# A change to a kernel

A Trainium2 kernel in Tile for eight cores. Each change is traced through the code before it is run; then its result is given, and at the end why.

## The inputs

From the reference program:

~~~python
kernel_name = 'mk_hybrid_d1_jaxref_r8_28cec6'
~~~

The reference program's inputs, by name, type and shape, before any split over the cores:

~~~text
L0_attn_a_x: bfloat16 [4, 512, 256]
L0_attn_a_w_y: bfloat16 [256, 256]
L0_attn_a_b_y: bfloat16 [256]
L0_attn_a_w_x: bfloat16 [256, 256]
L0_attn_a_b_x: bfloat16 [256]
L0_attn_a_conv_w: bfloat16 [4, 256]
L0_attn_a_conv_b: bfloat16 [256]
L0_attn_a_a_param: bfloat16 [256]
L0_attn_a_w_ig: bfloat16 [256, 256]
L0_attn_a_b_ig: bfloat16 [256]
L0_attn_a_w_ag: bfloat16 [256, 256]
L0_attn_a_b_ag: bfloat16 [256]
L0_attn_a_w_out: bfloat16 [256, 256]
L0_attn_a_b_out: bfloat16 [256]
L0_attn_b_wq: bfloat16 [256, 256]
L0_attn_b_wk: bfloat16 [256, 256]
L0_attn_b_wv: bfloat16 [256, 256]
L0_attn_b_tau: bfloat16 [1]
L0_attn_b_nu: bfloat16 [1]
L0_ffn_gate_w: bfloat16 [16, 256]
L0_ffn_w1: bfloat16 [16, 256, 176]
L0_ffn_w2: bfloat16 [16, 176, 256]
L0_ffn_sw1: bfloat16 [1, 256, 176]
L0_ffn_sw2: bfloat16 [1, 176, 256]
~~~

## The kernel

This version passes the check below.

~~~python
from concourse import mybir, bass
from concourse.libnrt import (
    PhysicalAddress,
    get_dma_mask_from_physical,
    logical_to_physical_core_id,
    TRN2_NUM_CORES_PER_NODE as NODE,
)
from concourse.masks import make_identity
ACT = mybir.ActivationFunctionType
ALU = mybir.AluOpType
AX = mybir.AxisListType
F32 = mybir.dt.float32
BF = mybir.dt.bfloat16
ALL = [list(range(8))]
EPS = 1e-5
def input_shard_spec():
    return {
        "L0_attn_a_x": (("core_a", "core_b"), "hbm", None),
        "L0_attn_b_wq": ("hbm", None),
        "L0_attn_b_wk": ("hbm", None),
        "L0_attn_b_wv": ("hbm", None),
    }
_PHYS = {}
def _phys(node_id):
    if node_id not in _PHYS:
        _PHYS[node_id] = [logical_to_physical_core_id(l, node_id, trn_type="TRN2") for l in range(NODE)]
    return _PHYS[node_id]
def arms(tc):
    for arm in tc.SwitchCoreId([mybir.EngineType.Pool], n=2 * NODE):
        phys = _phys(arm.node_id_4 & 1)
        l = phys.index(arm.pa.phys)
        first = l - l % 8
        yield l % 8, arm.pa.phys, phys[first:first + 8]
def mask_of(src, dst, n, taken=0):
    free = get_dma_mask_from_physical(src, dst) & ~taken
    es = [e for e in range(16) if free >> e & 1][:n]
    assert len(es) == n
    return sum(1 << e for e in es)
def transfer(out, in_, dst, mask, sem):
    pa = PhysicalAddress.from_phys(dst)
    return bass.RemoteDMATransfer(
        dma_engine_mask=mask,
        srcs=[in_],
        dsts=[bass.Dst(out, rid=pa.rid, pnc=pa.pnc, write_sem=sem)],
    )
def kernel(tc, ins, outs):
    nc = tc.nc
    A = lambda n: ins["L0_attn_a_" + n]
    B = lambda n: ins["L0_attn_b_" + n]
    Fn = lambda n: ins["L0_ffn_" + n]
    out = outs[0]
    V, S, G, T = nc.vector, nc.scalar, nc.gpsimd, nc.tensor
    import contextlib
    with contextlib.ExitStack() as es:
        cst = es.enter_context(tc.sbuf_pool(name="cst", bufs=1))
        wk_ = es.enter_context(tc.sbuf_pool(name="wrk", bufs=2))
        ps = es.enter_context(tc.psum_pool(name="ps", bufs=2))
        ET = mybir.EngineType
        es.enter_context(tc.manual_schedule(engines={ET.Activation, ET.DVE, ET.PE, ET.Pool}))
        def tl(shape, dt, name):
            return cst.tile(shape, dt, name=name)
        def big(name="big"):
            return ps.tile([128, 1024], F32, tag="big", name=name)
        def sm(name="sm"):
            return ps.tile([128, 512], F32, tag="sm", name=name)
        def smb(name="smb"):
            return ps.tile([128, 1024], BF, tag="sm", name=name)
        def acc(name="acc"):
            return ps.tile([128, 1024], F32, tag="acc", name=name, bufs=1)
        V_ = lambda ap: ap.rearrange("p (q c) -> p c q", c=2)
        x0 = tl([128, 2, 256], BF, "x0")
        nc.sync.dma_start(out=x0[:], in_=A("x")[0].rearrange("(b p) d -> p b d", p=128))
        wx = tl([128, 2, 256], BF, "wx")
        nc.scalar.dma_start(out=wx[:], in_=A("w_x")[:, :].rearrange("(p c) l -> p c l", c=2))
        vecs = tl([128, 4, 2], BF, "vecs")
        def ldvec(i, n):
            nc.sync.dma_start(out=vecs[:, i, :], in_=A(n)[:].rearrange("(p c) -> p c", c=2))
        ldvec(0, "a_param")
        cwb = tl([128, 4, 256], BF, "cwb")
        nc.scalar.dma_start(out=cwb[:], in_=A("conv_w")[:, :].partition_broadcast(128))
        wy = tl([128, 2, 256], BF, "wy")
        nc.sync.dma_start(out=wy[:], in_=A("w_y")[:, :].rearrange("(p c) l -> p c l", c=2))
        cw4 = tl([4, 256], BF, "cw4")
        bxb = tl([4, 256], BF, "bxb")
        brow = tl([5, 256], BF, "brow")
        nc.sync.dma_start(out=cw4[:], in_=A("conv_w")[:, :])
        nc.sync.dma_start(out=bxb[:], in_=A("b_x")[:].partition_broadcast(4))
        ldvec(3, "b_y")
        wig = tl([128, 2, 256], BF, "wig")
        wag = tl([128, 2, 256], BF, "wag")
        nc.sync.dma_start(out=wag[:], in_=A("w_ag")[:, :].rearrange("(p c) l -> p c l", c=2))
        nc.sync.dma_start(out=brow[4:5, :], in_=A("conv_b")[:].partition_broadcast(1))
        ldvec(1, "b_ag")
        ldvec(2, "b_ig")
        nc.sync.dma_start(out=wig[:], in_=A("w_ig")[:, :].rearrange("(p c) l -> p c l", c=2))
        gw = tl([16, 256], BF, "gw")
        nc.sync.dma_start(out=gw[:], in_=Fn("gate_w")[:, :])
        wo = tl([128, 2, 256], BF, "wo")
        nc.sync.dma_start(out=wo[:], in_=A("w_out")[:, :].rearrange("(p c) l -> p c l", c=2))
        bo = tl([1, 256], BF, "bo")
        nc.sync.dma_start(out=bo[:], in_=A("b_out")[:].partition_broadcast(1))
        wqkv = tl([128, 3, 256], BF, "wqkv")
        for i, n in enumerate(["wq", "wk"]):
            for j in range(2):
                nc.sync.dma_start(out=wqkv[64 * j:64 * j + 64, i, :], in_=B(n)[:, :].rearrange("(g i r) d -> i g r d", g=2, i=2)[j])
        nc.sync.dma_start(out=wqkv[:, 2, :], in_=B("wv")[:, :])
        w1 = tl([128, 17, 2, 176], BF, "w1")
        w1d = Fn("w1")
        for q in range(2):
            nc.sync.dma_start(out=w1[:, 8 * q:8 * q + 8], in_=w1d[8 * q:8 * q + 8].rearrange("e (p c) h -> p e c h", c=2))
        nc.sync.dma_start(out=w1[:, 16], in_=Fn("sw1")[0].rearrange("(p c) h -> p c h", c=2))
        tn = tl([128, 2], BF, "tn")
        nc.sync.dma_start(out=tn[:, 0:1], in_=B("tau")[:].partition_broadcast(128))
        nc.sync.dma_start(out=tn[:, 1:2], in_=B("nu")[:].partition_broadcast(128))
        w2 = tl([128, 24, 256], BF, "w2")
        w2d = Fn("w2")
        nc.sync.dma_start(out=w2[:, 22, :], in_=Fn("sw2")[0, 0:128, :])
        nc.sync.dma_start(out=w2[0:48, 23, :], in_=Fn("sw2")[0, 128:176, :])
        for g in range(4):
            for q in range(4):
                nc.sync.dma_start(out=w2[32 * q:32 * q + 32, 5 * g:5 * g + 5, :], in_=w2d[4 * g + q, 0:160, :].rearrange("(c r) d -> r c d", r=32))
        for q in range(8):
            nc.sync.dma_start(out=w2[16 * q:16 * q + 16, 20:22, :], in_=w2d[:, 160:176, :].rearrange("(i q) p d -> q p i d", q=8)[q])
        fin = tl([128, 8, 2, 256], BF, "fin")
        nc.sync.dma_start(out=fin[:].rearrange("p r b d -> p r (b d)"), in_=A("x")[0].rearrange("(p b) d -> p (b d)", p=128).unsqueeze(1).to_broadcast([128, 8, 512]))
        S.preload_act_table_set("natural_log_exp_and_others")
        wrm = tl([128, 512], BF, "wrm")
        V.memset(wrm[:], 0.0)
        hsrc = tl([128, 2], F32, "hsrc")
        V.memset(hsrc[:, 0:1], 1.0)
        V.memset(hsrc[:, 1:2], 0.0)
        epst = tl([128, 1], F32, "epst")
        V.memset(epst[:], EPS)
        one23 = tl([128, 1], F32, "one23")
        V.memset(one23[:], 1.0 + 2.0 ** -23)
        lnh = tl([128, 1], F32, "lnh")
        V.memset(lnh[:], float(-0.6931471805599453))
        tiny = tl([128, 1], F32, "tiny")
        V.memset(tiny[:], 2.0 ** -63)
        e8 = tl([128, 1], F32, "e8")
        V.memset(e8[:], 1e-8)
        z256 = tl([128, 256], F32, "z256")
        V.memset(z256[:], 0.0)
        hsnd = tl([128, 2, 2], F32, "hsnd")
        V.memset(hsnd[:, 1], 0.0)
        hal = tl([128, 2, 2, 3], BF, "hal")
        V.memset(hal[:, 1], 0.0)
        gs8 = tl([128, 2, 8], F32, "gs8")
        V.memset(gs8[:, :, 4:8], -9.0)
        ident = tl([128, 128], BF, "ident")
        make_identity(nc, ident[:])
        def warm(n, rhs=None):
            wps = sm("wps")
            for _ in range(n):
                r = wrm[:] if rhs is None else rhs
                T.matmul(out=wps[:, 0:r.shape[1]], lhsT=wrm[:, 0:128], rhs=r, start=True, stop=True)
        warm(11)
        hm = tl([128, 1], F32, "hm")
        with tc.collective(replica_groups=ALL, shared_outs=[hm[:]], sems=1, alternate_barrier_sems=True) as cc:
            for r, me, chip in arms(tc):
                cc.remote_dma_fused([transfer(hm[:], hsrc[:, r % 2:r % 2 + 1], chip[r ^ 1], mask_of(me, chip[r ^ 1], 4), cc.sems[0].sem)])
            mrow = tl([5, 256], BF, "mrow")
            G.memset(mrow[:], 1.0)
            G.affine_select(out=mrow[:, 0:3], in_=mrow[:, 0:3], pattern=[[1, 3]], compare_op=ALU.is_ge, fill=0.0, base=-3, channel_multiplier=1)
            ones = tl([1, 128], BF, "ones")
            G.memset(ones[:], 1.0)
            cc.wait_inc(cc.sems[0], 4, acquire=[hm[:]])
        def stats2(xin, st, mv):
            for b in range(2):
                V.bn_stats(out=st[:, b, :], in_=xin[:, b, :])
            for b in range(2):
                V.bn_aggr(out=mv[:, b, :], in_=st[:, b, :])
        def stats(xin, b, st, mv):
            V.bn_stats(out=st[:, b, :], in_=xin[:, b, :])
            V.bn_aggr(out=mv[:, b, :], in_=st[:, b, :])
        def rstd(mv, rs, sl):
            S.activation(out=rs[:, sl], in_=mv[:, sl, 1], func=ACT.Ln, bias=epst[:])
            S.activation(out=rs[:, sl], in_=rs[:, sl], func=ACT.Exp, scale=-0.5)
        def center(xin, xn, mv, rs, b):
            V.tensor_scalar(out=xn[:, b, :], in0=xin[:, b, :], scalar1=mv[:, b, 0:1], scalar2=rs[:, b:b + 1], op0=ALU.subtract, op1=ALU.mult)
        def lnt():
            return (wk_.tile([128, 2, 6], F32, name="st"), wk_.tile([128, 2, 2], F32, name="mv"),
                    wk_.tile([128, 2], F32, name="rs"), wk_.tile([128, 2, 256], BF, name="xn"))
        def transpose_b(xn, pt, b):
            for c in range(2):
                T.transpose(out=pt[:, c * 256 + b * 128:c * 256 + (b + 1) * 128], in_=V_(xn[:, b, :])[:, c], identity=ident[:])
        ptv = lambda pt: pt[:, 0:512].rearrange("p (c b t) -> p c b t", c=2, b=2)
        st, mv, rs, xn = lnt()
        stats2(x0, st, mv)
        ap_ = vecs[:, 0, :]
        spa = tl([128, 2], F32, "spa")
        rstd(mv, rs, slice(0, 2))
        S.activation(out=spa[:], in_=ap_, func=ACT.Abs)
        S.activation(out=spa[:], in_=spa[:], func=ACT.Exp, scale=-1.0)
        S.activation(out=spa[:], in_=spa[:], func=ACT.Ln, bias=1.0)
        S.preload_act_table_set("gelu_and_others")
        wk = tl([128, 2, 4, 256], BF, "wk")
        def wkk(k):
            V.tensor_tensor(out=wk[:, :, k, :], in0=wx[:], in1=cwb[:, k:k + 1, :].to_broadcast([128, 2, 256]), op=ALU.mult)
        xT = tl([128, 2, 260], BF, "xT")
        center(x0, xn, mv, rs, 1)
        center(x0, xn, mv, rs, 0)
        pt = smb("pt")
        transpose_b(xn, pt, 1)
        transpose_b(xn, pt, 0)
        wkk(3)
        V.tensor_copy(out=hal[:, 0], in_=ptv(pt)[:, :, 1, 125:128])
        hin = tl([128, 2, 3], BF, "hin")
        h5 = tl([128, 1], F32, "h5")
        with tc.collective(replica_groups=ALL, shared_outs=[hin[:]], sems=1, alternate_barrier_sems=True) as cc:
            for r, me, chip in arms(tc):
                cc.remote_dma_fused([transfer(hin[:], hal[:, r % 2], chip[r ^ 1], mask_of(me, chip[r ^ 1], 4), cc.sems[0].sem)])
            G.tensor_tensor(out=brow[0:4, :], in0=cw4[:], in1=bxb[:], op=ALU.mult)
            G.tensor_scalar(out=mrow[:, 0:3], in0=mrow[:, 0:3], scalar1=hm[0:5, 0:1], scalar2=None, op0=ALU.max)
            G.tensor_scalar(out=h5[:], in0=hm[:], scalar1=-0.5, scalar2=0.5, op0=ALU.mult, op1=ALU.add)
            cc.wait_inc(cc.sems[0], 4, acquire=[hin[:]])
        tri = tl([128, 128], BF, "tri")
        G.memset(tri[:], 1.0)
        G.affine_select(out=tri[:], in_=tri[:], pattern=[[1, 128]], compare_op=ALU.is_ge, fill=0.0, base=0, channel_multiplier=-1)
        qkv = tl([128, 4, 24, 32], BF, "qkv")
        G.memset(qkv[:, :, :, 16:32], 0.0)
        G.memset(qkv[:, :, 8:16, 16:18], 1.0)
        G.memset(qkv[:, :, 16:24, 16], 1.0)
        cbx = tl([128, 2, 4, 32], BF, "cbx")
        G.memset(cbx[:], 0.0)
        w1p = tl([128, 2, 22, 128], BF, "w1p")
        def pack(copy, g):
            for c in range(2):
                copy(out=w1p[:, c, 5 * g:5 * g + 5, :].rearrange("p k (q r) -> p k q r", r=32), in_=w1[:, 4 * g:4 * g + 4, c, 0:160].rearrange("p q (k r) -> p k q r", r=32))
        pack(G.tensor_copy, 0)
        pack(G.tensor_copy, 1)
        V.tensor_copy(out=xT[:, :, 131:259], in_=ptv(pt)[:, :, 1])
        V.tensor_copy(out=xT[:, :, 3:131], in_=ptv(pt)[:, :, 0])
        for k in (2, 1, 0):
            wkk(k)
        byf = tl([128, 2], F32, "byf")
        V.tensor_copy(out=byf[:], in_=vecs[:, 3, :])
        V.tensor_copy(out=xT[:, :, 0:3], in_=hin[:])
        spm = tl([128, 2], F32, "spm")
        c2 = tl([128, 2], F32, "c2")
        hb = tl([128, 2, 2], F32, "hb")
        V.tensor_scalar(out=hb[:], in0=vecs[:, 1:3, :], scalar1=0.5, scalar2=None, op0=ALU.mult)
        V.tensor_scalar(out=spm[:], in0=ap_, scalar1=0.0, scalar2=None, op0=ALU.max)
        V.tensor_tensor(out=c2[:], in0=spa[:], in1=spm[:], op=ALU.add)
        V.tensor_scalar(out=c2[:], in0=c2[:], scalar1=-4.0, scalar2=None, op0=ALU.mult)
        warm(4, wk[:, 0, 3, :])
        py = sm("py")
        pc = big("pc")
        pcm = [pc[:, 0:256], pc[:, 512:768]]
        def tap(m, k):
            for c in range(2):
                T.matmul(out=pcm[m], lhsT=V_(wk[:, c, k, :])[:, m], rhs=xT[:, c, k:k + 256], start=(k == 3 and c == 0), stop=False)
        for m in range(2):
            tap(m, 3)
        for m in range(2):
            for c in range(2):
                T.matmul(out=py[:, m * 256:(m + 1) * 256], lhsT=V_(wy[:, c, :])[:, m], rhs=xT[:, c, 3:259], start=c == 0, stop=c == 1)
        for m in range(2):
            for k in (2, 1, 0):
                tap(m, k)
            T.matmul(out=pcm[m], lhsT=V_(brow[:])[:, m], rhs=mrow[:], start=False, stop=True)
        yg = tl([128, 2, 256], BF, "yg")
        for m in range(2):
            S.activation(out=yg[:, m, :], in_=py[:, m * 256:(m + 1) * 256], func=ACT.Gelu, bias=byf[:, m:m + 1])
        S.preload_act_table_set("exp_and_others")
        cv = tl([128, 2, 256], BF, "cv")
        for m in range(2):
            V.tensor_copy(out=cv[:, m], in_=pcm[m])
        pa = big("pa")
        th = tl([128, 2, 256], F32, "th")
        tx = tl([128, 2, 256], F32, "tx")
        warm(3, wk[:, 0, 0, :])
        for g, w in ((0, wag), (1, wig)):
            for m in range(2):
                for c in range(2):
                    T.matmul(out=pa[:, g * 512 + m * 256:g * 512 + (m + 1) * 256], lhsT=V_(w[:, c, :])[:, m], rhs=cv[:, c, :], start=c == 0, stop=c == 1)
        a = tl([128, 2, 256], F32, "a")
        a2 = tl([128, 2, 256], F32, "a2")
        mu = tl([128, 2, 256], F32, "mu")
        nx = tl([128, 2, 256], F32, "nx")
        hh = tl([128, 2, 256], F32, "hh")
        ca = tl([128, 2, 256], F32, "ca")
        hy = tl([128, 2, 256], BF, "hy")
        cy = tl([128, 2, 256], BF, "cy")
        for m in range(2):
            S.activation(out=th[:, m, :], in_=pa[:, m * 256:(m + 1) * 256], func=ACT.Tanh, bias=hb[:, 0, m:m + 1], scale=0.5)
        for m in range(2):
            S.activation(out=a[:, m, :], in_=th[:, m, :], func=ACT.Exp, bias=c2[:, m:m + 1], scale=c2[:, m:m + 1])
        for m in range(2):
            S.activation(out=tx[:, m, :], in_=pa[:, 512 + m * 256:512 + (m + 1) * 256], func=ACT.Tanh, bias=hb[:, 1, m:m + 1], scale=0.5)
        S.preload_act_table_set("natural_log_exp_and_others")
        for m in range(2):
            V.tensor_tensor(out=a2[:, m, :], in0=a[:, m, :], in1=a[:, m, :], op=ALU.mult)
        for m in range(2):
            S.activation(out=mu[:, m], in_=a2[:, m], func=ACT.Ln, bias=one23[:], scale=-1.0)
            S.activation(out=mu[:, m], in_=mu[:, m], func=ACT.Exp, scale=0.5, bias=lnh[:])
        for m in range(2):
            V.scalar_tensor_tensor(out=nx[:, m], in0=tx[:, m], scalar=1.0, in1=cv[:, m], op0=ALU.add, op1=ALU.mult)
        for m in range(2):
            V.tensor_tensor_scan(out=ca[:, m, :], data0=a[:, m, :], data1=z256[:], initial=1.0, op0=ALU.mult, op1=ALU.add)
        for m in range(2):
            V.tensor_scalar(out=mu[:, m, 0:1], in0=mu[:, m, 0:1], scalar1=h5[:, 0:1], scalar2=None, op0=ALU.max)
            V.tensor_tensor(out=nx[:, m], in0=nx[:, m], in1=mu[:, m], op=ALU.mult)
            V.tensor_tensor_scan(out=hh[:, m, :], data0=a[:, m, :], data1=nx[:, m, :], initial=0.0, op0=ALU.mult, op1=ALU.add)
        V.tensor_copy(out=hsnd[:, 0], in_=hh[:, :, 255])
        h0 = tl([128, 2], F32, "h0")
        with tc.collective(replica_groups=ALL, shared_outs=[h0[:]], sems=1, alternate_barrier_sems=True) as cc:
            for r, me, chip in arms(tc):
                cc.remote_dma_fused([transfer(h0[:], hsnd[:, r % 2], chip[r ^ 1], mask_of(me, chip[r ^ 1], 4), cc.sems[0].sem)])
            cc.wait_inc(cc.sems[0], 4, acquire=[h0[:]])
        V.tensor_tensor(out=hy[:, 0], in0=hh[:, 0], in1=yg[:, 0], op=ALU.mult)
        V.tensor_tensor(out=hy[:, 1], in0=hh[:, 1], in1=yg[:, 1], op=ALU.mult)
        V.tensor_tensor(out=cy[:], in0=ca[:], in1=yg[:], op=ALU.mult)
        wo2 = tl([128, 2, 256], BF, "wo2")
        for c in range(2):
            V.tensor_scalar(out=wo2[:, c, :], in0=wo[:, c, :], scalar1=h0[:, c:c + 1], scalar2=None, op0=ALU.mult)
        gwT = tl([128, 2, 16], BF, "gwT")
        wT = tl([128, 2, 384], BF, "wT")
        pg = smb("pg")
        for c in range(2):
            T.transpose(out=pg[:, c * 16:(c + 1) * 16], in_=V_(gw[:])[:, c], identity=ident[0:16, 0:16])
        pw = smb("pw")
        for i in range(3):
            for c in range(2):
                T.transpose(out=pw[:, c * 384 + i * 128:c * 384 + (i + 1) * 128], in_=V_(wqkv[:, i, :])[:, c], identity=ident[:])
        warm(19)
        S.copy(out=gwT[:], in_=pg[:, 0:32].rearrange("p (c e) -> p c e", c=2))
        for c in range(2):
            S.copy(out=w1p[:, c, 20:22, :].rearrange("p k (q r) -> p (k q) r", r=16), in_=w1[:, 0:16, c, 160:176])
        pack(S.copy, 2)
        pack(S.copy, 3)
        S.copy(out=wT[:], in_=pw[:, 0:768].rearrange("p (c e) -> p c e", c=2))
        x1 = tl([128, 2, 256], F32, "x1")
        po = acc("po")
        for b in range(2):
            o = po[:, 512 * b:512 * b + 256]
            T.matmul(out=o, lhsT=ones[:], rhs=bo[:], start=True, stop=False)
            for c in range(2):
                T.matmul(out=o, lhsT=hy[:, c, b * 128:(b + 1) * 128], rhs=wo[:, c, :], start=False, stop=False)
        for b in range(2):
            for c in range(2):
                T.matmul(out=po[:, 512 * b:512 * b + 256], lhsT=cy[:, c, b * 128:(b + 1) * 128], rhs=wo2[:, c, :], start=False, stop=c == 1)
        warm(14, cy[:, 0, :])
        ln = lnt()
        for b in range(2):
            V.tensor_tensor(out=x1[:, b, :], in0=po[:, 512 * b:512 * b + 256], in1=x0[:, b, :], op=ALU.add)
        stats2(x1, ln[0], ln[1])
        tnf = tl([128, 2], F32, "tnf")
        ntau = tl([128, 1], F32, "ntau")
        V.tensor_copy(out=tnf[:], in_=tn[:])
        V.tensor_scalar(out=ntau[:], in0=tnf[:, 0:1], scalar1=-1.0, scalar2=None, op0=ALU.mult)
        V.tensor_tensor(out=ntau[:], in0=ntau[:], in1=tnf[:, 0:1], op=ALU.min)
        MASKS = [[i] * 32 for i in range(4)] + [[4 + 2 * i] * 16 + [5 + 2 * i] * 16 for i in range(2)]
        ORD = [23, 22] + list(range(22))
        def w1chunk(ch, c):
            if ch < 22:
                return w1p[:, c, ch, :]
            return w1[:, 16, c, 0:128] if ch == 22 else w1[:, 16, c, 128:176]
        cbt = tl([128, 6, 256], BF, "cbt")
        hid = tl([128, 24, 256], BF, "hid")
        def moe(xin, ln, emit):
            st, mv, rs, xn = ln
            rstd(mv, rs, slice(0, 2))
            S.preload_act_table_set("silu_and_others")
            center(xin, xn, mv, rs, 0)
            center(xin, xn, mv, rs, 1)
            pt = smb("pt")
            transpose_b(xn, pt, 0)
            transpose_b(xn, pt, 1)
            xt = wk_.tile([128, 2, 256], BF, name="xt")
            V.tensor_copy(out=xt[:], in_=pt[:, 0:512].rearrange("p (c t) -> p c t", c=2))
            pg = sm("pgate")
            for b in range(2):
                for c in range(2):
                    T.matmul(out=pg[:, b * 16:(b + 1) * 16], lhsT=xt[:, c, b * 128:(b + 1) * 128], rhs=gwT[:, c, :], start=c == 0, stop=c == 1)
            s = wk_.tile([128, 2, 16], F32, name="s")
            S.activation(out=s[:], in_=pg[:, 0:32].rearrange("p (b e) -> p b e", b=2), func=ACT.Tanh, scale=0.5)
            def up(q):
                pw = big("pw1")
                for j in range(4):
                    ch = ORD[q * 4 + j]
                    n = 48 if ch == 23 else 128
                    for c in range(2):
                        T.matmul(out=pw[0:n, j * 256:(j + 1) * 256], lhsT=w1chunk(ch, c), rhs=xt[:, c, :], start=c == 0, stop=c == 1)
                if q > 0:
                    S.activation(out=hid[:, q * 4:q * 4 + 4, :], in_=pw[:].rearrange("p (j t) -> p j t", j=4), func=ACT.Silu)
                else:
                    S.activation(out=hid[0:48, 0, :], in_=pw[0:48, 0:256], func=ACT.Silu)
                    S.activation(out=hid[:, 1:4, :], in_=pw[:, 256:1024].rearrange("p (j t) -> p j t", j=3), func=ACT.Silu)
            sv = s[:].rearrange("p b (g i j) -> p (b g) i j", i=2, j=2)
            mx = wk_.tile([128, 8, 2], F32, name="mx")
            sp = wk_.tile([128, 8, 2], F32, name="sp")
            t1 = wk_.tile([128, 8], F32, name="t1")
            t2 = wk_.tile([128, 8], F32, name="t2")
            tp = wk_.tile([128, 2, 16], F32, name="tp")
            g8 = wk_.tile([128, 2, 8], F32, name="g8")
            m8 = wk_.tile([128, 2, 8], F32, name="m8")
            dn = wk_.tile([128, 2], F32, name="dn")
            cbm = wk_.tile([128, 2, 16], F32, name="cbm")
            V.tensor_tensor(out=mx[:], in0=sv[:, :, :, 0], in1=sv[:, :, :, 1], op=ALU.max)
            V.tensor_tensor(out=sp[:], in0=sv[:, :, :, 0], in1=sv[:, :, :, 1], op=ALU.add)
            V.tensor_scalar(out=tp[:], in0=s[:], scalar1=1.0, scalar2=None, op0=ALU.add)
            V.tensor_tensor(out=t1[:], in0=mx[:, :, 0], in1=mx[:, :, 1], op=ALU.add)
            V.tensor_tensor(out=t2[:], in0=sp[:, :, 0], in1=sp[:, :, 1], op=ALU.max)
            V.tensor_tensor(out=gs8[:, :, 0:4], in0=t1[:].rearrange("p (b g) -> p b g", b=2), in1=t2[:].rearrange("p (b g) -> p b g", b=2), op=ALU.max)
            for b in range(2):
                V.max(out=g8[:, b, :], in_=gs8[:, b, :])
            for b in range(2):
                V.scalar_tensor_tensor(out=tp[:, b, :].rearrange("p (g i) -> p g i", g=4), in0=gs8[:, b, 0:4].unsqueeze(2).to_broadcast([128, 4, 4]), scalar=g8[:, b, 1:2],
                                       in1=tp[:, b, :].rearrange("p (g i) -> p g i", g=4), op0=ALU.is_ge, op1=ALU.mult)
            for b in range(2):
                V.max(out=m8[:, b, :], in_=tp[:, b, :])
            V.scalar_tensor_tensor(out=dn[:], in0=m8[:, :, 0], scalar=2e-20, in1=m8[:, :, 1], op0=ALU.add, op1=ALU.add)
            for b in range(2):
                V.scalar_tensor_tensor(out=cbm[:, b, :], in0=tp[:, b, :], scalar=m8[:, b, 1:2], in1=tp[:, b, :], op0=ALU.is_ge, op1=ALU.mult)
            V.reciprocal(out=dn[:], in_=dn[:])
            dnb = lambda n: dn[:].unsqueeze(2).unsqueeze(3).to_broadcast([128, 2, 4, n])
            V.tensor_tensor(out=cbx[:, :, :, 0:4], in0=cbm[:].rearrange("p b (i q) -> p b q i", q=4), in1=dnb(4), op=ALU.mult)
            for i in range(2):
                V.tensor_tensor(out=cbx[:, :, :, 4 + 2 * i:6 + 2 * i], in0=cbm[:, :, 8 * i:8 * i + 8].rearrange("p b (q t) -> p b q t", t=2), in1=dnb(2), op=ALU.mult)
            for q in range(4):
                up(q)
            pct = smb("pct")
            for b in range(2):
                T.transpose(out=pct[:, b * 128:(b + 1) * 128], in_=cbx[:, b].rearrange("p q s -> p (q s)"), identity=ident[:])
            ct = wk_.tile([128, 256], BF, name="ct")
            V.tensor_copy(out=ct[:], in_=pct[:, 0:256])
            ac = acc("ac")
            def down(ks, b):
                for k in ks:
                    ch = ORD[k]
                    n = 48 if ch == 23 else 128
                    T.matmul(out=ac[:, 512 * b:512 * b + 256], lhsT=hid[0:n, k, b * 128:(b + 1) * 128], rhs=w2[0:n, ch, :], start=k == 0, stop=k == 23)
            def weigh(lo, hi, n):
                for k in range(lo, hi):
                    V.stream_shuffle(out=cbt[:, k, :].bitcast(F32), in_=ct[:].bitcast(F32), mask=MASKS[k])
                w = cbt[:, lo:hi, :] if n == hi - lo else cbt[:, lo:hi, :].to_broadcast([128, n, 256])
                h = hid[:, 2 + 5 * lo:2 + 5 * lo + n, :]
                V.tensor_tensor(out=h, in0=h, in1=w, op=ALU.mult)
            up(4)
            down([0, 1], 0)
            down([0, 1], 1)
            up(5)
            S.preload_act_table_set("natural_log_exp_and_others")
            for g in range(4):
                weigh(g, g + 1, 5)
            weigh(4, 6, 2)
            for g in range(2):
                for b in range(2):
                    down(range(2 + 5 * g, 7 + 5 * g), b)
            down(range(12, 24), 0)
            emit(0, ac[:, 0:256])
            down(range(12, 24), 1)
            emit(1, ac[:, 512:768])
        x2 = tl([128, 2, 256], F32, "x2")
        l2 = lnt()
        def emit1(b, p):
            V.tensor_tensor(out=x2[:, b, :], in0=p, in1=x1[:, b, :], op=ALU.add)
            stats(x2, b, l2[0], l2[1])
        moe(x1, ln, emit1)
        pt = smb("pt3")
        xa = []
        for b in range(2):
            rstd(l2[1], l2[2], slice(b, b + 1))
            center(x2, l2[3], l2[1], l2[2], b)
            transpose_b(l2[3], pt, b)
            xt3 = tl([128, 2, 128], BF, "xt3%d" % b)
            S.copy(out=xt3[:], in_=ptv(pt)[:, :, b])
            x_ = tl([128, 2, 2, 128], BF, "xa%d" % b)
            xa.append(x_)
            with tc.collective(replica_groups=ALL, shared_outs=[x_[:]], sems=1, alternate_barrier_sems=True) as cc:
                for r, me, chip in arms(tc):
                    m1 = mask_of(me, chip[r ^ 1], 8)
                    m2 = mask_of(me, me, 8, m1)
                    cc.remote_dma_fused([transfer(x_[:, r % 2], xt3[:], chip[r ^ 1], m1, cc.sems[0].sem),
                                         transfer(x_[:, r % 2], xt3[:], me, m2, cc.sems[0].sem)])
                cc.wait_inc(cc.sems[0], 16, acquire=[x_[:]])
        qkT = tl([128, 4, 512], BF, "qkT")
        pqs, sss = [], []
        pvr = acc("pvr")
        for b in range(2):
            pq = big("pq")
            for hf in range(2):
                for c in range(2):
                    T.matmul(out=pq[:, hf * 512:hf * 512 + 256], lhsT=xa[b][:, hf, c, :], rhs=wT[:, c, 0:256], start=c == 0, stop=c == 1)
            pqs.append(pq[:].rearrange("p (t x) -> p t x", t=2)[:, :, 0:256])
            sss.append(wk_.tile([128, 2, 16], F32, name="ss"))
        for b in range(2):
            for hf in range(2):
                for c in range(2):
                    T.matmul(out=pvr[:, (2 * hf + b) * 128:(2 * hf + b) * 128 + 128], lhsT=xa[b][:, hf, c, :], rhs=wT[:, c, 256:384], start=c == 0, stop=c == 1)
        def invnorm(ss):
            S.activation(out=ss, in_=ss, func=ACT.Ln, bias=tiny[:])
            S.activation(out=ss, in_=ss, func=ACT.Exp, scale=0.5)
            S.activation(out=ss, in_=ss, func=ACT.Ln, bias=e8[:])
            S.activation(out=ss, in_=ss, func=ACT.Exp, scale=-1.0)
        def square(b):
            sq = wk_.tile([128, 2, 256], F32, name="sq")
            S.activation(out=sq[:], in_=pqs[b], func=ACT.Square)
            V.tensor_reduce(out=sss[b][:].rearrange("p t h -> p (t h)"), in_=sq[:].rearrange("p t (h d) -> p (t h) d", d=16), axis=AX.X, op=ALU.add)
            invnorm(sss[b][:])
        def scale_qk(b):
            V.tensor_tensor(out=qkv[:, b:4:2, 0:16, 0:16], in0=pqs[b].rearrange("p t (h d) -> p t h d", d=16), in1=sss[b][:].unsqueeze(3).to_broadcast([128, 2, 16, 16]), op=ALU.mult)
        def flip(tb, eng):
            pt = smb("ptq")
            for g in range(4):
                T.transpose(out=pt[:, g * 128:(g + 1) * 128], in_=qkv[:, tb, g * 4:(g + 1) * 4, :].rearrange("p h d -> p (h d)"), identity=ident[:])
            eng(out=qkT[:, :, tb * 128:(tb + 1) * 128], in_=pt[:, 0:512].rearrange("p (g t) -> p g t", g=4))
        square(0)
        scale_qk(0)
        square(1)
        flip(0, V.tensor_copy)
        flip(2, V.tensor_copy)
        scale_qk(1)
        flip(1, S.copy)
        flip(3, V.tensor_copy)
        vsq = tl([128, 32, 16], F32, "vsq")
        vss = tl([128, 32], F32, "vss")
        vr = pvr[:, 0:512].rearrange("p (h d) -> p h d", d=16)
        S.activation(out=vsq[:], in_=vr, func=ACT.Square)
        V.tensor_reduce(out=vss[:], in_=vsq[:], axis=AX.X, op=ALU.add)
        def scale_v():
            invnorm(vss[:])
            V.tensor_scalar(out=vss[:], in0=vss[:], scalar1=tnf[:, 1:2], scalar2=None, op0=ALU.mult)
            V.tensor_tensor(out=qkv[:, :, 16:24, 0:16], in0=pvr[:, 0:512].rearrange("p (t h d) -> p t h d", t=4, d=16), in1=vss[:].rearrange("p (t h) -> p t h", t=4).unsqueeze(3).to_broadcast([128, 4, 8, 16]), op=ALU.mult)
        OFF = [0, 512, 1024, 896]
        pT = tl([128, 8, 1280], BF, "pT")
        att = tl([128, 2, 4, 64], BF, "att")
        rec = tl([128, 4, 8], F32, "rec")
        atr = [tl([128, 2, 2, 64], BF, "atr%d" % g) for g in range(2)]
        x3 = tl([128, 2, 256], F32, "x3")
        def scores(hd, kb, o):
            g, j = hd // 4, hd % 4
            T.matmul(out=o, lhsT=qkT[32 * j:32 * j + 32, 2 + g, kb * 128:(kb + 1) * 128], rhs=qkT[32 * j:32 * j + 32, g, kb * 128:512], start=True, stop=True)
        def probs(j):
            p3 = sm("p3")
            for i in range(2):
                hd = j + 4 * i
                p1 = big("p1")
                scores(hd, 0, p1[:, 0:512])
                scores(hd, 1, p1[:, 512:896])
                scores(hd, 3, p1[:, 896:1024])
                scores(hd, 2, p3[:, i * 256:(i + 1) * 256])
                S.activation(out=pT[:, hd, 0:1024], in_=p1[:], func=ACT.Exp, scale=tnf[:, 0:1], bias=ntau[:])
            S.activation(out=pT[:, j:j + 5:4, 1024:1280], in_=p3[:].rearrange("p (i t) -> p i t", i=2), func=ACT.Exp, scale=tnf[:, 0:1], bias=ntau[:])
            for i in range(2):
                hd = j + 4 * i
                for o in (0, 512, 896):
                    V.tensor_tensor(out=pT[:, hd, o:o + 128], in0=pT[:, hd, o:o + 128], in1=tri[:], op=ALU.mult)
            V.tensor_tensor(out=pT[:, j:j + 5:4, 1024:1152], in0=pT[:, j:j + 5:4, 1024:1152], in1=tri[:].unsqueeze(1).to_broadcast([128, 2, 128]), op=ALU.mult)
        def pvmm(j):
            for i in range(2):
                sl, hd = j + 4 * i, 4 * (j // 2) + 2 * i + j % 2
                for qb in range(4):
                    for kb in range(qb + 1):
                        o = OFF[kb] + (qb - kb) * 128
                        T.matmul(out=pv[:, qb * 256 + hd * 32:qb * 256 + hd * 32 + 17], lhsT=pT[:, sl, o:o + 128], rhs=qkv[:, kb, 16 + hd, 0:17], start=kb == 0, stop=kb == qb)
        l3 = lnt()
        def send(g):
            pvv = pv[:].rearrange("p (q h d) -> p q h d", q=4, d=32)[:, :, 4 * g:4 * g + 4]
            rr = rec[:, :, 4 * g:4 * g + 4]
            V.reciprocal(out=rr, in_=pvv[:, :, :, 16])
            V.tensor_tensor(out=att[:, g].rearrange("p q (h d) -> p q h d", d=16), in0=pvv[:, :, :, 0:16], in1=rr.unsqueeze(3).to_broadcast([128, 4, 4, 16]), op=ALU.mult)
            with tc.collective(replica_groups=ALL, shared_outs=[atr[g][:]], sems=1, alternate_barrier_sems=True) as cc:
                for r, me, chip in arms(tc):
                    p = r % 2
                    m1 = mask_of(me, chip[r ^ 1], 8)
                    m2 = mask_of(me, me, 8, m1)
                    cc.remote_dma_fused([transfer(atr[g][:, p], att[:, g, 2 * (1 - p):2 * (1 - p) + 2], chip[r ^ 1], m1, cc.sems[0].sem),
                                         transfer(atr[g][:, p], att[:, g, 2 * p:2 * p + 2], me, m2, cc.sems[0].sem)])
                cc.wait_inc(cc.sems[0], 16, acquire=[atr[g][:]])
        def add3(g, b):
            V.tensor_tensor(out=x3[:, b, :].rearrange("p (s c) -> p s c", s=2)[:, :, 64 * g:64 * g + 64], in0=x2[:, b, :].rearrange("p (s c) -> p s c", s=2)[:, :, 64 * g:64 * g + 64],
                            in1=atr[g][:, :, b, :], op=ALU.add)
        probs(0)
        scale_v()
        pv = acc("pv")
        probs(1)
        pvmm(0)
        probs(2)
        pvmm(1)
        send(0)
        probs(3)
        pvmm(2)
        add3(0, 0)
        add3(0, 1)
        pvmm(3)
        send(1)
        warm(12, att[:, 1].rearrange("p q c -> p (q c)"))
        for b in range(2):
            add3(1, b)
        stats2(x3, l3[0], l3[1])
        yo = [tl([128, 256], BF, "yo%d" % b) for b in range(2)]
        def emit2(b, p):
            V.tensor_tensor(out=yo[b][:], in0=p, in1=x3[:, b, :], op=ALU.add)
        moe(x3, l3, emit2)
        with tc.collective(replica_groups=ALL, shared_outs=[fin[:]], sems=2, alternate_barrier_sems=True) as cc:
            for b in range(2):
                for r, me, chip in arms(tc):
                    cc.remote_dma_fused([transfer(fin[:, r, b], yo[b][:], chip[0], mask_of(me, chip[0], 16 if r < 4 else 8), cc.sems[b].sem)])
            for b in range(2):
                for r, me, chip in arms(tc):
                    if r == 0:
                        cc.wait_inc(cc.sems[b], 96, acquire=[fin[:, :, b]])
        ov = out[:, :, :].rearrange("b t d -> (b t) d").rearrange("(r k p) d -> p r k d", p=128, k=2)
        for b in range(2):
            nc.sync.dma_start(out=ov[:, :, b], in_=fin[:, :, b])
~~~

## The check

Each version is built for the chip and then run in the instruction-level simulator with its race detector on. The run must end, and the outputs must be finite and agree with the reference within bounds. A version can fail by a data race, a semaphore race, a deadlock, NaN or inf, wrong values, a read of memory that it has not written, or a refusal by the build. The simulator fills memory that was never written with NaN and refuses most reads of bytes that still belong to an earlier tile. Tile gives a tile its slot at its first write; tiles of one tag take their slots in the order in which the code first writes them, while other ready work may be reordered; a deadlock over slots is found when the kernel is built.

## Change 1, to the kernel above

~~~diff
--- before.py
+++ after.py
@@ -65,8 +65,8 @@
             return ps.tile([128, 512], F32, tag="sm", name=name)
         def smb(name="smb"):
             return ps.tile([128, 1024], BF, tag="sm", name=name)
-        def acc(name="acc"):
-            return ps.tile([128, 1024], F32, tag="acc", name=name, bufs=1)
+        def accs(name="acc"):
+            return [ps.tile([128, 512], F32, tag="acc%d" % b, name=name + str(b), bufs=1) for b in range(2)]
         V_ = lambda ap: ap.rearrange("p (q c) -> p c q", c=2)
         x0 = tl([128, 2, 256], BF, "x0")
         nc.sync.dma_start(out=x0[:], in_=A("x")[0].rearrange("(b p) d -> p b d", p=128))
@@ -149,8 +149,8 @@
         V.memset(gs8[:, :, 4:8], -9.0)
         ident = tl([128, 128], BF, "ident")
         make_identity(nc, ident[:])
-        def warm(n, rhs=None):
-            wps = sm("wps")
+        def warm(n, rhs=None, early=True):
+            wps = accs("wps")[0] if early else sm("wps")
             for _ in range(n):
                 r = wrm[:] if rhs is None else rhs
                 T.matmul(out=wps[:, 0:r.shape[1]], lhsT=wrm[:, 0:128], rhs=r, start=True, stop=True)
@@ -165,9 +165,10 @@
             ones = tl([1, 128], BF, "ones")
             G.memset(ones[:], 1.0)
             cc.wait_inc(cc.sems[0], 4, acquire=[hm[:]])
+        row = lambda x, b: x[b] if isinstance(x, list) else x[:, b, :]
         def stats2(xin, st, mv):
             for b in range(2):
-                V.bn_stats(out=st[:, b, :], in_=xin[:, b, :])
+                V.bn_stats(out=st[:, b, :], in_=row(xin, b))
             for b in range(2):
                 V.bn_aggr(out=mv[:, b, :], in_=st[:, b, :])
         def stats(xin, b, st, mv):
@@ -177,7 +178,7 @@
             S.activation(out=rs[:, sl], in_=mv[:, sl, 1], func=ACT.Ln, bias=epst[:])
             S.activation(out=rs[:, sl], in_=rs[:, sl], func=ACT.Exp, scale=-0.5)
         def center(xin, xn, mv, rs, b):
-            V.tensor_scalar(out=xn[:, b, :], in0=xin[:, b, :], scalar1=mv[:, b, 0:1], scalar2=rs[:, b:b + 1], op0=ALU.subtract, op1=ALU.mult)
+            V.tensor_scalar(out=xn[:, b, :], in0=row(xin, b), scalar1=mv[:, b, 0:1], scalar2=rs[:, b:b + 1], op0=ALU.subtract, op1=ALU.mult)
         def lnt():
             return (wk_.tile([128, 2, 6], F32, name="st"), wk_.tile([128, 2, 2], F32, name="mv"),
                     wk_.tile([128, 2], F32, name="rs"), wk_.tile([128, 2, 256], BF, name="xn"))
@@ -331,20 +332,20 @@
         pack(S.copy, 3)
         S.copy(out=wT[:], in_=pw[:, 0:768].rearrange("p (c e) -> p c e", c=2))
         x1 = tl([128, 2, 256], F32, "x1")
-        po = acc("po")
+        po = accs("po")
         for b in range(2):
-            o = po[:, 512 * b:512 * b + 256]
+            o = po[b][:, 0:256]
             T.matmul(out=o, lhsT=ones[:], rhs=bo[:], start=True, stop=False)
+            T.matmul(out=o, lhsT=ident[:], rhs=x0[:, b, :], start=False, stop=False)
             for c in range(2):
                 T.matmul(out=o, lhsT=hy[:, c, b * 128:(b + 1) * 128], rhs=wo[:, c, :], start=False, stop=False)
         for b in range(2):
             for c in range(2):
-                T.matmul(out=po[:, 512 * b:512 * b + 256], lhsT=cy[:, c, b * 128:(b + 1) * 128], rhs=wo2[:, c, :], start=False, stop=c == 1)
-        warm(14, cy[:, 0, :])
+                T.matmul(out=po[b][:, 0:256], lhsT=cy[:, c, b * 128:(b + 1) * 128], rhs=wo2[:, c, :], start=False, stop=c == 1)
+        warm(14, cy[:, 0, :], False)
         ln = lnt()
-        for b in range(2):
-            V.tensor_tensor(out=x1[:, b, :], in0=po[:, 512 * b:512 * b + 256], in1=x0[:, b, :], op=ALU.add)
-        stats2(x1, ln[0], ln[1])
+        pov = [po[b][:, 0:256] for b in range(2)]
+        stats2(pov, ln[0], ln[1])
         tnf = tl([128, 2], F32, "tnf")
         ntau = tl([128, 1], F32, "ntau")
         V.tensor_copy(out=tnf[:], in_=tn[:])
@@ -358,7 +359,7 @@
             return w1[:, 16, c, 0:128] if ch == 22 else w1[:, 16, c, 128:176]
         cbt = tl([128, 6, 256], BF, "cbt")
         hid = tl([128, 24, 256], BF, "hid")
-        def moe(xin, ln, emit):
+        def moe(xin, ln, emit, idle=lambda: None):
             st, mv, rs, xn = ln
             rstd(mv, rs, slice(0, 2))
             S.preload_act_table_set("silu_and_others")
@@ -375,6 +376,7 @@
                     T.matmul(out=pg[:, b * 16:(b + 1) * 16], lhsT=xt[:, c, b * 128:(b + 1) * 128], rhs=gwT[:, c, :], start=c == 0, stop=c == 1)
             s = wk_.tile([128, 2, 16], F32, name="s")
             S.activation(out=s[:], in_=pg[:, 0:32].rearrange("p (b e) -> p b e", b=2), func=ACT.Tanh, scale=0.5)
+            idle()
             def up(q):
                 pw = big("pw1")
                 for j in range(4):
@@ -425,12 +427,12 @@
                 T.transpose(out=pct[:, b * 128:(b + 1) * 128], in_=cbx[:, b].rearrange("p q s -> p (q s)"), identity=ident[:])
             ct = wk_.tile([128, 256], BF, name="ct")
             V.tensor_copy(out=ct[:], in_=pct[:, 0:256])
-            ac = acc("ac")
+            ac = accs("ac")
             def down(ks, b):
                 for k in ks:
                     ch = ORD[k]
                     n = 48 if ch == 23 else 128
-                    T.matmul(out=ac[:, 512 * b:512 * b + 256], lhsT=hid[0:n, k, b * 128:(b + 1) * 128], rhs=w2[0:n, ch, :], start=k == 0, stop=k == 23)
+                    T.matmul(out=ac[b][:, 0:256], lhsT=hid[0:n, k, b * 128:(b + 1) * 128], rhs=w2[0:n, ch, :], start=k == 0, stop=k == 23)
             def weigh(lo, hi, n):
                 for k in range(lo, hi):
                     V.stream_shuffle(out=cbt[:, k, :].bitcast(F32), in_=ct[:].bitcast(F32), mask=MASKS[k])
@@ -449,20 +451,23 @@
                 for b in range(2):
                     down(range(2 + 5 * g, 7 + 5 * g), b)
             down(range(12, 24), 0)
-            emit(0, ac[:, 0:256])
+            emit(0, ac[0][:, 0:256])
             down(range(12, 24), 1)
-            emit(1, ac[:, 512:768])
+            emit(1, ac[1][:, 0:256])
         x2 = tl([128, 2, 256], F32, "x2")
         l2 = lnt()
         def emit1(b, p):
             V.tensor_tensor(out=x2[:, b, :], in0=p, in1=x1[:, b, :], op=ALU.add)
             stats(x2, b, l2[0], l2[1])
-        moe(x1, ln, emit1)
+            rstd(l2[1], l2[2], slice(b, b + 1))
+            center(x2, l2[3], l2[1], l2[2], b)
+        def keep():
+            for b in range(2):
+                S.copy(out=x1[:, b, :], in_=pov[b])
+        moe(pov, ln, emit1, keep)
         pt = smb("pt3")
         xa = []
         for b in range(2):
-            rstd(l2[1], l2[2], slice(b, b + 1))
-            center(x2, l2[3], l2[1], l2[2], b)
             transpose_b(l2[3], pt, b)
             xt3 = tl([128, 2, 128], BF, "xt3%d" % b)
             S.copy(out=xt3[:], in_=ptv(pt)[:, :, b])
@@ -477,7 +482,7 @@
                 cc.wait_inc(cc.sems[0], 16, acquire=[x_[:]])
         qkT = tl([128, 4, 512], BF, "qkT")
         pqs, sss = [], []
-        pvr = acc("pvr")
+        pvr = accs("pvr")[0]
         for b in range(2):
             pq = big("pq")
             for hf in range(2):
@@ -489,17 +494,22 @@
             for hf in range(2):
                 for c in range(2):
                     T.matmul(out=pvr[:, (2 * hf + b) * 128:(2 * hf + b) * 128 + 128], lhsT=xa[b][:, hf, c, :], rhs=wT[:, c, 256:384], start=c == 0, stop=c == 1)
-        def invnorm(ss):
+        def invnorm(ss, vec=False):
             S.activation(out=ss, in_=ss, func=ACT.Ln, bias=tiny[:])
             S.activation(out=ss, in_=ss, func=ACT.Exp, scale=0.5)
-            S.activation(out=ss, in_=ss, func=ACT.Ln, bias=e8[:])
-            S.activation(out=ss, in_=ss, func=ACT.Exp, scale=-1.0)
+            if vec:
+                V.tensor_scalar(out=ss, in0=ss, scalar1=1e-8, scalar2=None, op0=ALU.add)
+                V.reciprocal(out=ss, in_=ss)
+            else:
+                S.activation(out=ss, in_=ss, func=ACT.Ln, bias=e8[:])
+                S.activation(out=ss, in_=ss, func=ACT.Exp, scale=-1.0)
         def square(b):
             sq = wk_.tile([128, 2, 256], F32, name="sq")
             S.activation(out=sq[:], in_=pqs[b], func=ACT.Square)
             V.tensor_reduce(out=sss[b][:].rearrange("p t h -> p (t h)"), in_=sq[:].rearrange("p t (h d) -> p (t h) d", d=16), axis=AX.X, op=ALU.add)
             invnorm(sss[b][:])
         def scale_qk(b):
+            V.tensor_scalar(out=sss[b][:, :, 0:8], in0=sss[b][:, :, 0:8], scalar1=tnf[:, 0:1], scalar2=None, op0=ALU.mult)
             V.tensor_tensor(out=qkv[:, b:4:2, 0:16, 0:16], in0=pqs[b].rearrange("p t (h d) -> p t h d", d=16), in1=sss[b][:].unsqueeze(3).to_broadcast([128, 2, 16, 16]), op=ALU.mult)
         def flip(tb, eng):
             pt = smb("ptq")
@@ -520,7 +530,7 @@
         S.activation(out=vsq[:], in_=vr, func=ACT.Square)
         V.tensor_reduce(out=vss[:], in_=vsq[:], axis=AX.X, op=ALU.add)
         def scale_v():
-            invnorm(vss[:])
+            invnorm(vss[:], True)
             V.tensor_scalar(out=vss[:], in0=vss[:], scalar1=tnf[:, 1:2], scalar2=None, op0=ALU.mult)
             V.tensor_tensor(out=qkv[:, :, 16:24, 0:16], in0=pvr[:, 0:512].rearrange("p (t h d) -> p t h d", t=4, d=16), in1=vss[:].rearrange("p (t h) -> p t h", t=4).unsqueeze(3).to_broadcast([128, 4, 8, 16]), op=ALU.mult)
         OFF = [0, 512, 1024, 896]
@@ -541,8 +551,8 @@
                 scores(hd, 1, p1[:, 512:896])
                 scores(hd, 3, p1[:, 896:1024])
                 scores(hd, 2, p3[:, i * 256:(i + 1) * 256])
-                S.activation(out=pT[:, hd, 0:1024], in_=p1[:], func=ACT.Exp, scale=tnf[:, 0:1], bias=ntau[:])
-            S.activation(out=pT[:, j:j + 5:4, 1024:1280], in_=p3[:].rearrange("p (i t) -> p i t", i=2), func=ACT.Exp, scale=tnf[:, 0:1], bias=ntau[:])
+                S.activation(out=pT[:, hd, 0:1024], in_=p1[:], func=ACT.Exp, bias=ntau[:])
+            S.activation(out=pT[:, j:j + 5:4, 1024:1280], in_=p3[:].rearrange("p (i t) -> p i t", i=2), func=ACT.Exp, bias=ntau[:])
             for i in range(2):
                 hd = j + 4 * i
                 for o in (0, 512, 896):
@@ -554,13 +564,15 @@
                 for qb in range(4):
                     for kb in range(qb + 1):
                         o = OFF[kb] + (qb - kb) * 128
-                        T.matmul(out=pv[:, qb * 256 + hd * 32:qb * 256 + hd * 32 + 17], lhsT=pT[:, sl, o:o + 128], rhs=qkv[:, kb, 16 + hd, 0:17], start=kb == 0, stop=kb == qb)
+                        T.matmul(out=pv[qb // 2][:, (qb % 2) * 256 + hd * 32:(qb % 2) * 256 + hd * 32 + 17], lhsT=pT[:, sl, o:o + 128], rhs=qkv[:, kb, 16 + hd, 0:17], start=kb == 0, stop=kb == qb)
         l3 = lnt()
         def send(g):
-            pvv = pv[:].rearrange("p (q h d) -> p q h d", q=4, d=32)[:, :, 4 * g:4 * g + 4]
-            rr = rec[:, :, 4 * g:4 * g + 4]
-            V.reciprocal(out=rr, in_=pvv[:, :, :, 16])
-            V.tensor_tensor(out=att[:, g].rearrange("p q (h d) -> p q h d", d=16), in0=pvv[:, :, :, 0:16], in1=rr.unsqueeze(3).to_broadcast([128, 4, 4, 16]), op=ALU.mult)
+            pvv = [pv[i][:].rearrange("p (q h d) -> p q h d", q=2, d=32)[:, :, 4 * g:4 * g + 4] for i in range(2)]
+            rr = [rec[:, 2 * i:2 * i + 2, 4 * g:4 * g + 4] for i in range(2)]
+            for i in range(2):
+                V.reciprocal(out=rr[i], in_=pvv[i][:, :, :, 16])
+            for i in range(2):
+                V.tensor_tensor(out=att[:, g, 2 * i:2 * i + 2].rearrange("p q (h d) -> p q h d", d=16), in0=pvv[i][:, :, :, 0:16], in1=rr[i].unsqueeze(3).to_broadcast([128, 2, 4, 16]), op=ALU.mult)
             with tc.collective(replica_groups=ALL, shared_outs=[atr[g][:]], sems=1, alternate_barrier_sems=True) as cc:
                 for r, me, chip in arms(tc):
                     p = r % 2
@@ -574,7 +586,7 @@
                             in1=atr[g][:, :, b, :], op=ALU.add)
         probs(0)
         scale_v()
-        pv = acc("pv")
+        pv = accs("pv")
         probs(1)
         pvmm(0)
         probs(2)
@@ -586,7 +598,7 @@
         add3(0, 1)
         pvmm(3)
         send(1)
-        warm(12, att[:, 1].rearrange("p q c -> p (q c)"))
+        warm(12, att[:, 1].rearrange("p q c -> p (q c)"), False)
         for b in range(2):
             add3(1, b)
         stats2(x3, l3[0], l3[1])
~~~

### Trace

1. Hunks in diff order.
 - `acc` (one 4 KiB tag) becomes `accs`: a list of two [128,512] F32 tiles, tags `acc0` and `acc1`, `bufs=1`.
 - `warm` gains `early`: it writes `accs("wps")[0]`, or `sm` when False.
 - `row` is added, so `stats2` and `center` accept a list.
 - The residual `x0` goes into `po` by an identity matmul; the two `x1` adds go; `stats2` reads `pov` in PSUM.
 - `moe` gains `idle`, called after the Tanh. `ac` is split into two tiles.
 - `emit1` takes over `rstd` and `center`. `keep` copies `pov` to `x1` on ScalarE.
 - `pvr` is `accs("pvr")[0]`. `invnorm` gets a VectorE form, used for `vss`.
 - tau moves from the Exp's `scale` to the q half of `sss`.
 - `pv` is split in two, with `pvmm` and `send` re-indexed. Two later `warm` calls pass False.

2. Does PSUM still fit? `big` takes 2 × 4 KiB, which is 4 banks; `sm` takes 2 × 2 KiB, which is 2 banks; `acc0` and `acc1` take one bank each. That is 8 of 8, as with the old two-bank `acc`.

3. Slot order on `acc0`. First writes in code order: wps(11), wps(4), wps(3), wps(19), `po[0]`, `ac[0]`, `pvr`, `pv[0]`, then the second `ac[0]`. On `acc1`: `po[1]`, `ac[1]`, `pv[1]`, `ac[1]`. The second members of the wps and pvr lists are never written, and a slot is taken only at the first write, so they hold nothing. The early wps tiles are touched by TensorE alone and precede `po[0]` on that queue, so `po` only waits for completed matmuls.

4. Can the longer life of `po` close a cycle? Its last readers are `S.copy(out=x1[:, b, :], in_=pov[b])`. ScalarE's order is: rstd, Tanh on `pg`, the two copies, then the Silus. The Tanh needs the gate matmuls, which need `xt`, the transposes and `center`. TensorE runs up(0) to up(3), the transposes of `cbx`, up(4), and only then `down([0, 1], 0)`, the first write of `ac[0]`. up(2) needs a `big` slot freed by a Silu after the copies, and the copies need nothing later from TensorE. The chain runs forward only.

5. Does `warm(14, cy[:, 0, :], False)` block on `sm`? The two earlier holders are `pg` and `pw`. `pg` is freed by `S.copy(out=gwT[:]...)`, which needs only the transposes into it. ScalarE's packing copies also need no TensorE output beyond `pw`. The next `sm` tile, `pt` in `moe`, takes the slot freed by the `wT` copy. No reader of wps exists to hold it up.

6. Is `po` arithmetically the old `x1`? `lhsT=ident[:]` with `rhs=x0[:, b, :]` gives ident.T @ x0 = x0, [128,256], both bf16, into fp32. The `ones`/`bo` matmul opens the group with `start=True`; the identity and `hy` matmuls continue, and `cy` with c == 1 stops. For b=0 and b=1 the groups are both open, but in different banks, so the bank-wide clear of written bits that the Trainium skill's PSUM page describes cannot hit the other group. `x0` and `ident` were both written far earlier.

7. Operand legality. `bn_stats` and `center` read one PSUM tensor on VectorE and write SBUF; the scalar pointers are SBUF. That keeps to the single PSUM tensor input which the Trainium skill's PSUM page allows. `moe` uses `xin` only in `center`, so a list never meets `[:, b, :]`. `stats` still gets the tile `x2`.

8. Could `keep` on ScalarE collide with VectorE reads of the same `po` bank? The copies sit behind the Tanh on ScalarE's FIFO; the Tanh's data come from `xt`, which comes from `center`, the last VectorE read of both banks. The reads are ordered by data. `x1` is then read by `emit1` on VectorE, an ordinary read after write on a tracked tile, so no stale `x1` reaches the sum.

9. `emit1` with the moved calls. b=0: `ac[0]` is added to `x1`, then stats, Ln and Exp on ScalarE, then `center`. The table `natural_log_exp_and_others` was loaded after up(5), and no Silu follows. Meanwhile TensorE runs `down(range(12, 24), 1)` into `ac[1]`, another bank. b=1 repeats. `l2` is allocated before `moe`; its `xn` and `rs` reuse the first `lnt` slots, whose last readers are the opening transposes and centers. `pt3` transposes read `l2[3]` after it is written.

10. `pvr`: (2·hf+b)·128 gives 0, 256, 128, 384, each 128 wide, ending at 512, inside one bank. Groups close one after another. Its slot follows `ac[0]`, freed by `emit1(0)`. Readers are `vsq` on ScalarE and the multiply in `scale_v`, the latter behind `vss`, hence behind `vsq`. `pv = accs("pv")` is written only after `scale_v()` has been issued, and waits for that release.

11. `invnorm(vss[:], True)`: sqrt by Ln and Exp, plus 1e-8, then reciprocal; the same function as Exp(−Ln(x+1e-8)). The operands are fp32 SBUF tiles. VectorE waits for two ScalarE instructions queued after probs(0)'s Exps; those need only TensorE scores, which need no later VectorE work.

12. Is tau applied once and to the right half? `sss` is [128,2,16]; columns 0:8 match `wT` columns 0:128, which is wq, and 8:16 match wk. `scores` uses `qkT[..., g]` (q) as rhs and `2 + g` (k) as lhsT. So each score is tau·q·k once, and both Exps drop `scale` but keep `bias=ntau[:]`. Padding columns 16:18 are ones for k but zero for q, so they add nothing. `tnf` was written before the first `moe`. The scaling happens once per b, since `scale_qk` is called once each.

13. `pvmm` and `send`. qb=0 gives pv[0] base 0; qb=1 gives pv[0] base 256; qb=3 with hd=7 gives pv[1] from 256+224=480 to 497. All are below 512. Heads for j=0,1 are 0 to 3, matching `send(0)`; j=2,3 give 4 to 7. In `send`, each `pvv[i]` is [128,2,4,32], `rr[i]` is [128,2,4], and the destination is `att[:, g, 2i:2i+2]` seen as [128,2,4,16]. The two loops cover all four q blocks before the transfer reads `att`. Where `send(0)` reads a bank that `pvmm(2)` writes next, Tile orders the pair within that tile.

14. Weighing. Nothing found fails. The riskiest new access is `po` kept as the residual until `keep`, against `ac` taking the same single slots; the `S.copy` lines ahead of the Silus close it, because `ac` waits for a release that depends only on earlier work. Next is the tau move, closed by the removal of `scale=tnf[:, 0:1]` from both Exps. A pass is forecast, with a small remainder for builder behaviour over the never-written list members.

Verdict before the run: it passes the check (chance of passing: 88 in 100).

### Result

The version passed the check.

## Why change 1 passed

A near version deadlocked:

~~~text
concourse.bass_interp.DeadlockException: Deadlock detected!
Tile wps0_1213 (needed by I-1215, InstMatmult from kernel.py::156) is waiting for a slot of tag 'acc0' of pool 'ps' (bufs=1); all of that tag's slots are held by po0_1199.
If the tiles on a line above must be live at the same time, raise bufs= for their tag or give some of them another tag.
Core 0, ins I-1216, InstMatmult from kernel.py::156 deadlocked waiting for instruction I-1215, InstMatmult from kernel.py::156 to start in instruction I-1216
Core 0, ins I-1217, InstMatmult from kernel.py::156 deadlocked waiting for instruction I-1216, InstMatmult from kernel.py::156 to start in instruction I-1217
[cut]
~~~

From that version to this one (the hunks that bear on the fault; 4 others are left out):

~~~diff
--- before.py
+++ after.py
@@ -150,6 +150,6 @@
         ident = tl([128, 128], BF, "ident")
         make_identity(nc, ident[:])
-        def warm(n, rhs=None):
-            wps = accs("wps")[0]
+        def warm(n, rhs=None, early=True):
+            wps = accs("wps")[0] if early else sm("wps")
             for _ in range(n):
                 r = wrm[:] if rhs is None else rhs
@@ -342,5 +343,5 @@
             for c in range(2):
                 T.matmul(out=po[b][:, 0:256], lhsT=cy[:, c, b * 128:(b + 1) * 128], rhs=wo2[:, c, :], start=False, stop=c == 1)
-        warm(14, cy[:, 0, :])
+        warm(14, cy[:, 0, :], False)
         ln = lnt()
         pov = [po[b][:, 0:256] for b in range(2)]
~~~

The place most likely to break is the longer life of `po`. `acc0` has `bufs=1`. `po[0]` is now read not just by `stats2` and `center`, but last by `S.copy(out=x1[:, b, :], in_=pov[b])` in `keep`. That copy stands behind the Tanh on ScalarE. The Tanh needs the gate matmuls, which need `xt` and so the transposes; those matmuls and transposes are queued behind `warm(14, ...)` on TensorE. A warm matmul that waits for `acc0` would therefore wait for work queued behind itself.

`warm(14, cy[:, 0, :], False)` prevents this: `sm("wps")` takes the slot `pg` leaves after the `gwT` copy, and nothing there depends on later TensorE work.

The near version lacked that choice; its warm was `wps = accs("wps")[0]`. Its message says `wps0_1213`, needed by I-1215, waits for tag `acc0`, whose slots are "held by po0_1199". The call is `warm(14, cy[:, 0, :])`: the holder is `po0`, the earlier warm calls precede `po`, and the later `warm(12, ...)` comes only after `ac[0]`, `pvr` and `pv[0]` have held that tag. The rule, a tile waits until its tag has a free slot, comes from the message. The cycle through `keep` comes from the code printed for change 1; the hunks left out of the last diff are listed as not bearing on the fault.

The trace in hindsight. The forecast was right. Steps 3, 4 and 5 decided it: slot order on `acc0`, a release by `keep` that needs only earlier work, and the 14-trip warm on `sm` behind `pg` and `pw`. The trace did not spell out that the same warm on `acc0` would close a cycle; the near version shows it. The result settles step 14's doubt about the list members that are never written: they do no harm at build. The pass agrees with steps 8, 12 and 13 but does not test each of them alone. None of this was run on a chip here.

To carry over. When a single-buffered PSUM tile gains a later reader, check every matmul that takes the same tag in between: where TensorE's order is fixed, as by `manual_schedule` here, and that reader depends on work queued behind the matmul on TensorE, the slot never frees.
